# A change to a kernel

A Trainium2 kernel in raw Bass. Each change is traced through the code before it is run; then its result is given, and at the end why.

## The inputs

From the reference program:

~~~python
kernel_name = 'mk_seq_postln_d1_jaxref_r8_ee95e3'
~~~

The reference program's inputs, by name, type and shape:

~~~text
L0_attn_x: float32 [32, 256, 128]
L0_attn_ln_l_g: float32 [128]
L0_attn_ln_l_b: float32 [128]
L0_attn_ln_g_g: float32 [128]
L0_attn_ln_g_b: float32 [128]
L0_attn_wl_in: float32 [384, 128]
L0_attn_bl_in: float32 [384]
L0_attn_wl_out: float32 [128, 128]
L0_attn_bl_out: float32 [128]
L0_attn_wg_in: float32 [384, 128]
L0_attn_bg_in: float32 [384]
L0_attn_wg_out: float32 [128, 128]
L0_attn_bg_out: float32 [128]
L0_ffn_Wg: float32 [128, 8]
L0_ffn_W1: float32 [8, 128, 512]
L0_ffn_b1: float32 [8, 512]
L0_ffn_W2: float32 [8, 512, 128]
L0_ffn_b2: float32 [8, 128]
~~~

## The kernel

This version passes the check below. Parts that the changes do not touch are left out, as marked.

~~~python
from contextlib import ExitStack
import concourse.bass as bass
from concourse import mybir
F32 = mybir.dt.float32
BF16 = mybir.dt.bfloat16
U32 = mybir.dt.uint32
ALU = mybir.AluOpType
ACT = mybir.ActivationFunctionType
AX = mybir.AxisListType.X
P = 128
B, S, D = 32, 256, 128
T = B * S
NH, DH = 16, 8
SCALE = DH ** -0.5
LW = 32
EPS = 1e-5
PAIR = 2 * S
LPAIR = B * LW // PAIR
NPAIR = LPAIR + T // PAIR
LU = 2 * LPAIR
U = LU + B
AHEAD = 2
# ... lines 23 to 27 left out
NBLK = S // LW
STACKS = 4
MAXROW = MASKROW + NBLK
# ... lines 31 to 47 left out
        self.sem, self.steps, self.base, self.k = sem, steps, 0, 0
# ... lines 49 to 64 left out
def upto(p, h=1):
    return p + 2 if p > 0 else h + 1 if p == 0 else 0
def batch(u):
    return u - LU
def build(nc, x, wqkv, bqk, bv_row, ln_cols, wo, bo_row, wg, w1, b1, w2, b2,
          eye_in, tri_in, blockq_in, blockk_in, tokid_in, slot_in, prio_in, out):
    ctx = ExitStack()
    with ctx:
# ... lines 73 to 81 left out
        stack = nc.dram_tensor("stack", [U, 2, P, TERMS, S], BF16, kind="Internal").ap()
# ... lines 83 to 89 left out
def layer(nc, ctx, c, x, needed_first, needed_later, needed_last, blockq_in, blockk_in, stack, x_local, routed, out,
# ... lines 91 to 95 left out
    def sem(name):
        return ctx.enter_context(nc.semaphore(name))
# ... lines 98 to 111 left out
    block_q = sb("block_q", [NBLK, S])
    block_k = sb("block_k", [NBLK, S])
    block_qb = sb("block_qb", [NBLK, S], BF16)
    block_kb = sb("block_kb", [NBLK, S], BF16)
    nomask = sb("nomask", [NBLK, 1, S], BF16)
    qs = sb("qs", [P, STACKS, NH // 2, S], BF16)
    ks = sb("ks", [P, STACKS, NH // 2, S], BF16)
    vp = sb("vp", [P, 6, 2, NH, 32])
    prob = sb("prob", [P, 8, 2 * 2 * S])
    mx = sb("mx", [P, 2, 2, NH])
# ... lines 122 to 124 left out
    oT = sb("oT", [P, 2 * S])
    rden = sb("rden", [P, 4, 8])
    oN = sb("oN", [P, 2, D])
    turned_T = sb("turned_T", [P, 2 * S])
    xr = sb("xr", [P, 2, 2, D])
    y = sb("y", [P, 2, 2, D])
    stats = sb("stats", [P, 2, 6])
    mv = sb("mv", [P, 2, 2])
    veps = sb("veps", [P, 2, 2])
    rstd = sb("rstd", [P, 2, 2])
    scale2 = sb("scale2", [P, 2])
    row = sb("row", [P, 3, 2, ROW])
    o1 = sb("o1", [P, 2, D])
    lmax = sb("lmax", [P, 2])
    shifted = sb("shifted", [P, 2, E])
    gexp = sb("gexp", [P, 2, E])
    gsum = sb("gsum", [P, 2])
    pri = sb("pri", [P, 2, E])
    pmax = sb("pmax", [P, 2])
    mask = sb("mask", [P, 2, E], BF16)
    count = sb("count", [P, 3, E])
    loc = sb("loc", [P, 2, 2, E])
    beyond = sb("beyond", [P, 2, E])
    place = sb("place", [P, 2, E])
    locslot = sb("locslot", [P, 2, E])
    slot = sb("slot", [P, 3, 2], U32)
    ps_b = ps("ps_b", [P, 2, 2 * S])
    ps_a = ps("ps_a", [P, 3, 2 * S])
    ps_o = ps("ps_o", [P, 2 * S])
    ps_m = ps("ps_m", [P, 2 * S])
    ps_f = ps("ps_f", [P, PAIR])
    ps_m_bf = ps_m[:].bitcast(BF16)
    first_loaded = sem("first_loaded")
    later_loaded = sem("later_loaded")
    last_loaded = sem("last_loaded")
    stacks_cleared = sem("stacks_cleared")
    v_cleared = sem("v_cleared")
    pow_set = sem("pow_set")
    mask_loaded = sem("mask_loaded")
    mask_cast = sem("mask_cast")
    mask_placed = sem("mask_placed")
    scaled = sem("scaled")
    constants_set = sem("constants_set")
    bv_ordered = sem("bv_ordered")
    routing_set = sem("routing_set")
    bv_is_turned = sem("bv_is_turned")
    bv_col_ready = sem("bv_col_ready")
    bv_projected = sem("bv_projected")
    bo_ready = sem("bo_ready")
    x_loaded = [sem(f"x_loaded{b}") for b in range(3)]
    fstats_taken = sem("fstats_taken")
    fmv_ready = sem("fmv_ready")
    fvar_ready = sem("fvar_ready")
    frstd_ready = sem("frstd_ready")
    xh_ready = sem("xh_ready")
    xT_ready = sem("xT_ready")
    xg_ready = sem("xg_ready")
    projected_q = sem("projected_q")
    projected_k = sem("projected_k")
    projected_v = sem("projected_v")
    part0_q = sem("part0_q")
    part0_k = sem("part0_k")
    rest_q = sem("rest_q")
    rest_k = sem("rest_k")
    part1_ready = sem("part1_ready")
    part2_ready = sem("part2_ready")
    v_placed = sem("v_placed")
    stack_stored = [sem(f"stack_stored{b}") for b in range(4)]
    stack_loaded = [sem(f"stack_loaded{b}") for b in range(STACKS)]
    xr_loaded = [sem("xr_loaded0"), sem("xr_loaded1")]
    routed_cleared = sem("routed_cleared")
    max_scores = sem("max_scores")
    max_done = sem("max_done")
    max_split = sem("max_split")
    max_turned = sem("max_turned")
    mT_ready = sem("mT_ready")
    max_rows = [sem("max_rows0"), sem("max_rows1")]
    scores = sem("scores")
    exp_done = sem("exp_done")
    pv_done = sem("pv_done")
    oT_ready = sem("oT_ready")
# ... lines 206 to 247 left out
    def first_pair(s):
        return s // 2 + AHEAD if s % 2 == 0 and s // 2 + AHEAD < NPAIR else None
    def second_pair(s):
        return s // 2 + AHEAD if s % 2 == 1 and s // 2 + AHEAD < NPAIR else None
    def banks(p, h=None):
        if p == 0 and h == 1:
            return dict(x=ps_o[:, S:2 * S], q=ps_a[:, 0, S:2 * S], k=ps_a[:, 1, S:2 * S])
        if p == 0 and h == 0:
            return dict(x=ps_f[:, 0:S], q=ps_b[:, 0, 0:S], k=ps_b[:, 1, 0:S])
        if p < AHEAD:
            return dict(x=ps_f[:], q=ps_b[:, 0], k=ps_b[:, 1], v=ps_a[:, 2])
        return dict(x=ps_f[:], q=ps_f[:], k=ps_f[:], v=ps_f[:])
    def columns(h):
        return slice(0, PAIR) if h is None else slice(h * S, (h + 1) * S)
    def part_of(p, slot, h=None):
        first = 12 * (p % 2)
        if h is not None:
            return part[:, first + 6 * h + slot]
        return part[:, first:first + 12].rearrange("p (h t) n -> p h t n", h=2)[:, :, slot]
    def by_unit(ap, h=None):
        return ap if h is not None else ap.rearrange("p (h n) -> p h n", h=2)
    @block.sync
    def _(sp):
        def load_x(p):
            b = p % 3
            wait(sp, xh_ready, upto(p - 3))
            if kind(p):
                for t in range(4):
                    n = 4 * (4 * p + t)
                    sp.dma_start(xt[:, b, t], x[n:n + 4, 0:LW, :]).then_inc(x_loaded[b], 16)
            else:
                sp.dma_start(xt[:, b], rows(x_t, 4 * (p - LPAIR), 4).rearrange("t p d -> p t d")).then_inc(x_loaded[b], 16)
        def store_stack(u):
            p, h = u // 2, u % 2
            sp.wait_ge(part2_ready, upto(p, h))
            first = 12 * (p % 2) + 6 * h
            for t0, n, apart in ((0, 3, 3), (3, 2, 4), (5, 1, 5)):
                src = part[:, first:first + 2 * apart].rearrange("p (s t) n -> p s t n", s=2)[:, :, 0:n]
                sp.dma_start(stack[u, :, :, t0:t0 + n, :].rearrange("s c t n -> c s (t n)"),
                             src.rearrange("p s t n -> p s (t n)")).then_inc(stack_stored[u % 4], 16)
        def place_mask(b0, n):
            sp.wait_ge(stacks_cleared, 2)
            sp.wait_ge(mask_cast, 2)
            for e in range(2):
                for dst, src in ((qs, block_qb), (ks, block_kb)):
                    at = HALF * e + MASKROW
                    sp.dma_start(dst[at:at + NBLK, b0:b0 + n].rearrange("p b g n -> p (b g) n"),
                                 src[:].unsqueeze(1).to_broadcast([NBLK, n * NH // 2, S])).then_inc(mask_placed, 16)
        def load_stack(u):
            b = u % STACKS
            wait(sp, scores, 16 * (u - STACKS + 1))
            sp.wait_ge(stack_stored[u % 4], 48 * (u // 4 + 1))
            if u < STACKS:
                sp.wait_ge(stacks_cleared, 2)
            if LU <= u < LU + STACKS:
                for e in range(2):
                    at = HALF * e + MASKROW
                    sp.dma_start(qs[at:at + NBLK, b],
                                 nomask[:].to_broadcast([NBLK, NH // 2, S])).then_inc(stack_loaded[b], 16)
            for s, dst in enumerate((qs, ks)):
                src = stack[u, s].rearrange("(g e d) t n -> e (d t) g n", e=2, d=DH)
                for e in range(2):
                    sp.dma_start(dst[HALF * e:HALF * e + STACK, b], src[e]).then_inc(stack_loaded[b], 16)
        def load_xr(u):
            h = u % 2
            wait(sp, y_ready, u - 1)
            if is_local(u):
                for t in range(2):
                    sp.dma_start(xr[:, h, t], x[8 * u + 4 * t:8 * u + 4 * t + 4, 0:LW, :]).then_inc(xr_loaded[h], 16)
                return
            if u == LU:
                sp.wait_ge(y_stored[0], 32)
            if u == LU + 3:
                sp.wait_ge(y_stored[0], 64)
                sp.wait_ge(y_stored[1], 64)
            at = batch(u)
            sp.dma_start(xr[0:LW, h, 0], x_local[at]).then_inc(xr_loaded[h], 16)
            sp.dma_start(xr[LW:P, h, 0], x[at, LW:P, :]).then_inc(xr_loaded[h], 16)
            sp.dma_start(xr[:, h, 1], x[at, P:S, :]).then_inc(xr_loaded[h], 16)
        def place_max(u, half):
            sp.wait_ge(mT_ready, 2 * u + half + 1)
            for e in range(2):
                at = HALF * e + MAXROW
                sp.dma_start(qs[at:at + 3, u % STACKS, 4 * half:4 * half + 4, :],
                             mT[12 * e:12 * e + 12, half, :]).then_inc(max_rows[half], 16)
        def store_y(u):
            sp.wait_ge(y_ready, u + 1)
            for t in range(2):
                sp.dma_start(x_local[8 * u + 4 * t:8 * u + 4 * t + 4],
                             y[:, u % 2, t]).then_inc(y_stored[u % 2], 16)
        def clear_routed(k):
            sp.wait_ge(constants_set, 1)
            sp.dma_start(rows(routed, k * (T // 8), T // 8).rearrange("(p t) r -> p (t r)", p=P),
                         c["empty"][:].rearrange("p t r -> p (t r)")).then_inc(routed_cleared, 16)
        def store_o1(u):
            g = batch(u)
            sp.wait_ge(o1_ready, g + 1)
            sp.dma_start(rows(out, g, 1).rearrange("o (t p) d -> p (o t) d", p=P), o1[:]).then_inc(o1_stored, 16)
        def step(u):
            p = first_pair(u)
            if there(u):
                place_max(u, 1)
            if u % 2 == 0 and 2 < u + 2 < U:
                load_stack(u + 2)
            if u == 0:
                load_stack(3)
            if routes(u - 3):
                store_o1(u - 3)
            if there(u):
                load_xr(u)
            if there(u - 2) and is_local(u - 2):
                store_y(u - 2)
            if there(u + 1):
                place_max(u + 1, 0)
            if u % 2 == 0 and 3 < u + 3 < U:
                load_stack(u + 3)
            if p is not None and p + 2 < NPAIR:
                load_x(p + 2)
            if u % 2 == 1 and u + 3 < U:
                store_stack(u + 3)
                store_stack(u + 4)
            if LU - 1 <= u < LU + 4:
                clear_routed(2 * (u - LU) + 1 if u > LU - 1 else 0)
            if LU <= u < LU + 3:
                clear_routed(2 * (u - LU) + 2)
            if u == LU + 8:
                tail.first_weights(sp)
# ... lines 375 to 393 stand in the diff
    @block.tensor
    def _(pe):
        def turn_first(half):
            pe.wait_ge(xh_ready, upto(0, half))
            for t in range(2):
                last = nc.tensor.transpose(banks(0, half)["x"][:, t * P:(t + 1) * P], xh[:, 0, 2 * half + t], c["ident"][:])
            last.then_inc(xT_ready, 1)
        def project_first(half):
            pe.wait_ge(xg_ready, upto(0, half))
            cols = columns(half)
            nc.tensor.matmul(banks(0, half)["q"], c["wqkv"][:, kind(0), 0:D], xg[:, cols],
                             start=True, stop=True).then_inc(projected_q, 1)
            nc.tensor.matmul(banks(0, half)["k"], c["wqkv"][:, kind(0), D:2 * D], xg[:, cols],
                             start=True, stop=True).then_inc(projected_k, 1)
        def turn_x(p, half):
            if half == 0:
                pe.wait_ge(xh_ready, upto(p))
                pe.wait_ge(xg_ready, upto(min(p, AHEAD) - 1))
                if p > AHEAD:
                    pe.wait_ge(v_placed, p)
            for t in (2 * half, 2 * half + 1):
                last = nc.tensor.transpose(banks(p)["x"][:, t * P:(t + 1) * P], xh[:, p % 2, t], c["ident"][:])
            if half == 1:
                last.then_inc(xT_ready, 1)
        def project_in(p, what, half):
            if half == 0:
                pe.wait_ge(xg_ready, upto(p))
                if what == "q" and p < AHEAD:
                    pe.wait_ge(rest_q, upto(p - 1))
                if what == "k":
                    pe.wait_ge(rest_k if p < AHEAD else rest_q, upto(p - 1) if p < AHEAD else upto(p))
                if what == "v":
                    wait(pe, v_placed if p < AHEAD else rest_k, p if p < AHEAD else upto(p))
            bank = banks(p)[what]
            w = c["wqkv"][:, kind(p)]
            if what == "v":
                for t in (2 * half, 2 * half + 1):
                    last = nc.tensor.matmul(bank[:, t * D:(t + 1) * D], xg[:, t * P:(t + 1) * P], w[:, 2 * D:3 * D],
                                            start=True, stop=True)
                if half == 1:
                    last.then_inc(projected_v, 1)
            elif what == "q":
                last = nc.tensor.matmul(bank[:, half * S:(half + 1) * S], w[:, 0:D], xg[:, half * S:(half + 1) * S],
                                        start=True, stop=True)
                if half == 1:
                    last.then_inc(projected_q, 1)
            else:
                last = nc.tensor.matmul(bank[:, half * S:(half + 1) * S], w[:, D:2 * D], xg[:, half * S:(half + 1) * S],
                                        start=True, stop=True)
                if half == 1:
                    last.then_inc(projected_k, 1)
        def turn_bv():
            pe.wait_ge(bv_ordered, 1)
            for k in range(2):
                last = nc.tensor.transpose(ps_m[:, k * D:(k + 1) * D], bv_turned[:, k], c["ident"][:])
            last.then_inc(bv_is_turned, 1)
        def project_bv():
            pe.wait_ge(bv_col_ready, 1)
            pe.wait_ge(later_loaded, 16 * len(needed_later))
            for k in range(2):
                last = nc.tensor.matmul(ps_m[:, k * D:(k + 1) * D], bv_col[:, k * D:(k + 1) * D], c["wo"][:, k],
                                        start=True, stop=True)
            last.then_inc(bv_projected, 1)
        def max_pass(u, hp, e, qt):
            b = u % STACKS
            if hp == 0 and e == 0 and qt == 0:
                extra = 0 if u < LU else 32
                pe.wait_ge(stack_loaded[b], 64 * (u // STACKS + 1) + extra)
                if u == 0:
                    pe.wait_ge(mask_placed, 64)
                if u == 2:
                    pe.wait_ge(mask_placed, 128)
            n = 16 * u + 2 * hp + e
            if qt == 0:
                wait(pe, max_done, n - 2)
                if n == 0:
                    pe.wait_ge(rest_k, upto(0))
                if n == 2:
                    pe.wait_ge(v_placed, AHEAD)
            keys = slice(qt * P, (qt + 1) * P) if is_local(u) else slice(0, S)
            half = slice(HALF * e, HALF * e + KMAX)
            ins = nc.tensor.matmul(ps_a[:, n % 3, qt * S:qt * S + keys.stop - keys.start],
                                   qs[half, b, hp, qt * P:(qt + 1) * P],
                                   ks[half, b, hp, keys], start=True, stop=True)
            if qt == 1:
                ins.then_inc(max_scores, 1)
        def exp_pass(u, hp, e, kt):
            if kt == 0:
                if e == 1 and hp % 4 == 0:
                    pe.wait_ge(max_rows[hp // 4], 32 * (u + 1))
                if e == 1 and u == 0 and hp == 0:
                    pe.wait_ge(rest_k, upto(AHEAD - 1))
                wait(pe, exp_done, 16 * u + 2 * hp - e)
            n = P if is_local(u) else S
            queries = slice(kt * P, (kt + 1) * P) if is_local(u) else slice(0, S)
            half = slice(HALF * e, HALF * e + KEXP)
            ins = nc.tensor.matmul(ps_b[:, 1 - e, kt * n:(kt + 1) * n],
                                   ks[half, u % STACKS, hp, kt * P:(kt + 1) * P],
                                   qs[half, u % STACKS, hp, queries], start=True, stop=True)
            if kt == 1:
                ins.then_inc(scores, 1)
        def score_half(u, hp, e):
            n = 8 * u + hp + LEAD
            for t in range(2):
                if there(u):
                    exp_pass(u, hp, 1 - e, t)
                if there(n // 8):
                    max_pass(n // 8, n % 8, e, t)
        def p_v(u, q, kt):
            if q == 0 and kt == 0:
                wait(pe, oT_ready, u)
                pe.wait_ge(v_placed, u // 2 + 1)
# ... lines 506 to 563 left out
        def fill(u, hp):
            first, second = first_pair(u), second_pair(u)
# ... lines 566 to 574 left out
            if hp == 1:
# ... lines 576 to 583 left out
                if first is not None:
                    turn_x(first, 0)
                    turn_x(first, 1)
            if hp == 2:
                if second is not None:
# ... lines 589 to 596 left out
            if hp == 3:
# ... lines 598 to 605 left out
                if first is not None:
                    project_in(first, "q", 0)
            if hp == 4:
# ... lines 609 to 614 left out
                if there(u - 1):
                    turn_oN(u - 1)
                if routes(u - 2):
                    turn_x1(u - 2)
                if first is not None:
                    project_in(first, "q", 1)
            if hp == 5:
                if there(u):
                    p_v(u, 1, 0)
                if routes(u - 2):
                    logits(u - 2)
                if there(u - 1):
                    project(u - 1)
            if hp == 6 and there(u):
                p_v(u, 1, 1)
                p_v(u, 2, 0)
            if hp == 7:
                if there(u):
                    p_v(u, 2, 1)
                if first is not None:
                    project_in(first, "k", 0)
                    project_in(first, "k", 1)
        pe.wait_ge(first_loaded, 16 * len(needed_first))
        turn_first(0)
        turn_first(1)
        pe.wait_ge(scaled, 1)
        project_first(0)
        project_first(1)
        project_in(0, "v", 0)
        project_in(0, "v", 1)
        for p in range(1, AHEAD):
            for half in range(2):
                turn_x(p, half)
            for what in "qkv":
                for half in range(2):
                    project_in(p, what, half)
        for n in range(LEAD):
# ... lines 652 to 660 stand in the diff
                turn_max(0, 0)
        for u in range(U + 3):
            for hp in range(8):
                score_half(u, hp, 0)
                score_half(u, hp, 1)
                fill(u, hp)
        pe.wait_ge(exp_done, 16 * U)
        pe.wait_ge(max_done, 16 * U)
        pe.wait_ge(oT_ready, U)
        pe.wait_ge(v_placed, NPAIR)
        tail.tensor(pe)
    @block.scalar
    def _(act):
        def scale_shift(p, h=None):
            act.wait_ge(xT_ready, upto(p, 1 if h is None else h))
            wait(act, projected_v, p)
            k = 2 * kind(p)
            nc.scalar.activation(xg[:, columns(h)], banks(p, h)["x"], ACT.Identity, scale=c["ln"][:, k:k + 1],
                                 bias=c["ln"][:, k + 1:k + 2]).then_inc(xg_ready, 1)
        def first_part_q(p, h=None):
            act.wait_ge(projected_q, upto(p, 1 if h is None else h))
            wait(act, stack_stored[(2 * p) % 4], 48 * (p // 2))
            wait(act, stack_stored[(2 * p + 1) % 4], 48 * (p // 2))
            nc.scalar.activation(part_of(p, 0, h), by_unit(banks(p, h)["q"], h), ACT.Identity,
                                 bias=bq_scaled[:, kind(p):kind(p) + 1]).then_inc(part0_q, 1)
        def first_part_k(p, h=None):
            act.wait_ge(projected_k, upto(p, 1 if h is None else h))
            nc.scalar.activation(part_of(p, 5, h), by_unit(banks(p, h)["k"], h), ACT.Identity,
                                 bias=c["bqk"][:, kind(p), 1:2]).then_inc(part0_k, 1)
        def second_part(p, h=None):
            act.wait_ge(rest_q, upto(p, 1 if h is None else h))
            act.wait_ge(rest_k, upto(p, 1 if h is None else h))
            first = 12 * (p % 2)
            halves = slice(0, 2) if h is None else slice(h, h + 1)
            nc.scalar.copy(part[:, first:first + 12].rearrange("p (h s t) n -> p s h t n", h=2, s=2)[:, :, halves, 1],
                           rest[:].rearrange("p s (h n) -> p s h n", h=2)[:, :, halves]).then_inc(part1_ready, 1)
        def place_v(p, h):
            act.wait_ge(projected_v, p + 1)
            wait(act, v_cleared, 3)
            if p >= AHEAD:
                wait(act, pv_done, 4 * (2 * p + h - 5))
            src = banks(p)["v"][:, 2 * h * D:2 * (h + 1) * D].rearrange("p (k u g j d) -> p (k u) g j d", k=2, u=2, g=2, j=4)
            dst = vp[:, (2 * p + h) % 6].rearrange("p k (u g j) w -> p (k u) g j w", g=2, j=4)
            for g in range(2):
                last = nc.scalar.copy(dst[:, :, g, :, 16 * g:16 * g + DH], src[:, :, g])
# ... lines 706 to 725 left out
        def copy_turned(u):
            first, end = (0 if there(u - 1) else S), (2 * S if routes(u - 2) else S)
# ... lines 728 to 733 left out
            nc.scalar.copy(turned_T[:, first:end], ps_m[:, first:end]).then_inc(turned_copied, 1)
# ... lines 735 to 757 left out
        def step(u):
            first, second = first_pair(u), second_pair(u)
# ... lines 760 to 762 left out
            if second is not None:
# ... lines 764 to 772 left out
            if first is not None:
                scale_shift(first)
            if second is not None:
# ... lines 776 to 780 left out
            if second is not None:
# ... lines 782 to 792 left out
            if first is not None:
                first_part_q(first)
            if second is not None:
# ... lines 796 to 807 left out
        for name, src in needed_first.items():
            act.dma_start(c[name][:], src).then_inc(first_loaded, 16)
# ... lines 810 to 812 left out
        for name, src in needed_later.items():
            act.dma_start(c[name][:], src).then_inc(later_loaded, 16)
# ... lines 815 to 826 left out
        for p in range(1, AHEAD):
# ... lines 828 to 839 left out
    def _(dve):
        def input_stats(p, tiles):
            if tiles[0] == 0:
                dve.wait_ge(x_loaded[p % 3], x_count(p))
            for t in tiles:
                last = nc.vector.bn_stats(fstats[:, t], xt[:, p % 3, t])
            if tiles[-1] == 3:
                last.then_inc(fstats_taken, 1)
        def input_variance(p):
            dve.wait_ge(fstats_taken, p + 1)
            wait(dve, xh_ready, upto(p - 2))
            for t in range(4):
                last = nc.vector.bn_aggr(fmv[:, p % 2, t], fstats[:, t])
            last.then_inc(fmv_ready, 1)
            dve.wait_ge(fmv_ready, p + 1)
            wait(dve, frstd_ready, p)
            nc.vector.tensor_scalar(fveps[:], fmv[:, p % 2, :, 1], EPS, None, ALU.add).then_inc(fvar_ready, 1)
        def take_rest_q(p, h=None):
            dve.wait_ge(part0_q, upto(p, 1 if h is None else h))
            wait(dve, part2_ready, upto(p - 1))
            nc.vector.scalar_tensor_tensor(out=by_unit(rest[:, 0, columns(h)], h), in0=by_unit(banks(p, h)["q"], h),
                                           scalar=bq_scaled[:, kind(p):kind(p) + 1],
                                           in1=part_of(p, 0, h), op0=ALU.add, op1=ALU.subtract).then_inc(rest_q, 1)
        def take_rest_k(p, h=None):
            dve.wait_ge(part0_k, upto(p, 1 if h is None else h))
            wait(dve, part2_ready, upto(p - 1))
            nc.vector.scalar_tensor_tensor(out=by_unit(rest[:, 1, columns(h)], h), in0=by_unit(banks(p, h)["k"], h),
                                           scalar=c["bqk"][:, kind(p), 1:2],
                                           in1=part_of(p, 5, h), op0=ALU.add, op1=ALU.subtract).then_inc(rest_k, 1)
        def normalize_first(p, halves):
            dve.wait_ge(frstd_ready, p + 1)
            for h in halves:
# ... lines 872 to 874 left out
                if p == 0 or h == 1:
                    last.then_inc(xh_ready, 1)
        def third_first(p, h=None):
            dve.wait_ge(part1_ready, upto(p, 1 if h is None else h))
            for s, (slot1, slot2) in enumerate(((1, 2), (4, 3))):
                last = nc.vector.tensor_tensor(part_of(p, slot2, h), by_unit(rest[:, s, columns(h)], h), part_of(p, slot1, h),
                                               ALU.subtract)
            last.then_inc(part2_ready, 1)
# ... lines 883 to 915 left out
        def norm_o(u):
            dve.wait_ge(rden_ready, u + 1)
            wait(dve, oN_turned, u)
            nc.vector.tensor_tensor(oN[:].rearrange("p t (g d) -> p (t g) d", d=DH).rearrange("p (a g) d -> p a g d", a=4),
                                    turned[:, :, :, 0:DH],
                                    rden[:].unsqueeze(3).to_broadcast([P, 4, 8, DH]), ALU.mult).then_inc(o_normed, 1)
        lg = ps_m[:, S:S + 2 * E].rearrange("p (t e) -> p t e", t=2)
        def logit_max(u):
            dve.wait_ge(logits_ready, batch(u) + 1)
            nc.vector.reduce_max(lmax[:], lg, axis=AX).then_inc(lmax_ready, 1)
        def shift_logits(u):
            g = batch(u)
            dve.wait_ge(lmax_ready, g + 1)
            nc.vector.tensor_tensor(shifted[:], lg, lmax[:].unsqueeze(2).to_broadcast([P, 2, E]),
                                    ALU.subtract).then_inc(logits_read, 1)
        def priorities(u):
            dve.wait_ge(logits_read, batch(u) + 1)
            nc.vector.scalar_tensor_tensor(out=pri[:], in0=shifted[:], scalar=0.0, in1=c["prio"][:],
                                           op0=ALU.is_ge, op1=ALU.mult).then_inc(pri_ready, 1)
        def top_priority(u):
            dve.wait_ge(pri_ready, batch(u) + 1)
            nc.vector.reduce_max(pmax[:], pri[:], axis=AX).then_inc(pmax_ready, 1)
        def expert_mask(u):
            g = batch(u)
            dve.wait_ge(pmax_ready, g + 1)
            wait(dve, places_ready, g)
            nc.vector.tensor_tensor(mask[:], pri[:], pmax[:].unsqueeze(2).to_broadcast([P, 2, E]),
                                    ALU.is_equal).then_inc(mask_ready, 1)
        def gate_sum(u):
            dve.wait_ge(gexp_ready, batch(u) + 1)
            nc.vector.reduce_sum(gsum[:], gexp[:], axis=AX).then_inc(gsum_ready, 1)
        def gate(u):
            g = batch(u)
            dve.wait_ge(gsum_ready, g + 1)
            nc.vector.reciprocal(row[:, g % 3, :, D], gsum[:]).then_inc(gate_ready, 1)
        def pick_slot(u):
            g = batch(u)
            dve.wait_ge(places_ready, g + 1)
            wait(dve, scattered[g % 3], 32 * (g // 3))
            nc.vector.reduce_max(slot[:, g % 3], locslot[:], axis=AX).then_inc(slot_ready, 1)
# ... lines 956 to 962 stand in the diff
            if at == (0, 1) and routes(u - 3):
                expert_mask(u - 3)
            if at == (1, 0) and routes(u - 3):
                gate_sum(u - 3)
            if at == (1, 1) and routes(u - 3):
                gate(u - 3)
            if at == (2, 0):
# ... lines 970 to 976 stand in the diff
                    norm_o(u - 1)
            if at == (4, 0) and late is not None:
                input_variance(late)
            if at == (5, 0) and early is not None:
                input_stats(early, (0, 1))
            if at == (5, 1) and u == LU:
                dve.wait_ge(last_loaded, 16 * len(needed_last))
                nc.vector.tensor_copy(c["base"][:, 1], c["slot0"][:, 0])
                nc.vector.tensor_copy(c["tri_bf"][:], c["tri"][:]).then_inc(routing_set, 1)
            if at == (5, 1) and routes(u - 3):
                pick_slot(u - 3)
            if at == (6, 0) and first is not None:
                take_rest_q(first)
            if at == (6, 1):
                if there(u - 1):
                    add_residual(u - 1)
                if routes(u - 2):
                    logit_max(u - 2)
            if at == (7, 0):
                if routes(u - 2):
                    shift_logits(u - 2)
                if routes(u - 1):
                    statistics(u - 1)
            if at == (7, 1):
                if routes(u - 2):
                    priorities(u - 2)
                if routes(u - 1):
                    mean_variance(u - 1)
        nc.vector.memset(c["powm"][:], -0.5).then_inc(pow_set, 1)
        nc.vector.memset(ks[:].bitcast(F32), TWO_MINUS_ONES).then_inc(stacks_cleared, 1)
        nc.vector.memset(nomask[:].bitcast(U32), 0).then_inc(stacks_cleared, 1)
        dve.wait_ge(mask_loaded, 32)
        nc.vector.tensor_copy(block_qb[:], block_q[:]).then_inc(mask_cast, 1)
        nc.vector.tensor_copy(block_kb[:], block_k[:]).then_inc(mask_cast, 1)
        input_stats(0, (0, 1, 2, 3))
        input_variance(0)
        dve.wait_ge(first_loaded, 16 * len(needed_first))
        nc.vector.tensor_scalar(bq_scaled[:], c["bqk"][:, :, 0], SCALE, None, ALU.mult)
        nc.vector.tensor_scalar(c["wqkv"][:, :, 0:D], c["wqkv"][:, :, 0:D], SCALE, None, ALU.mult).then_inc(scaled, 1)
        normalize_first(0, (0, 1))
        input_stats(1, (0, 1, 2, 3))
        input_variance(1)
        take_rest_q(0, 0)
        take_rest_k(0, 0)
        take_rest_q(0, 1)
        third_first(0, 0)
        take_rest_k(0, 1)
        third_first(0, 1)
        normalize_first(1, (0, 1))
        dve.wait_ge(v_cleared, 1)
        for g in range(2):
            dst = vp[:].rearrange("p c k (u g j) w -> p (c k u) g j w", g=2, j=4)
            nc.vector.memset(dst[:, :, g, :, 16 * g + DH:16 * g + DH + 1], 1.0).then_inc(v_cleared, 1)
# ... lines 1030 to 1038 stand in the diff
                last = nc.vector.tensor_copy(
# ... lines 1040 to 1053 stand in the diff
            for hp in range(8):
                n = 8 * u + hp + LEAD
                for e in range(2):
                    fill(u, hp, e)
                    if there(n // 8):
                        take_max(n // 8, n % 8, e)
        tail.vector(dve)
    @block.gpsimd
    def _(pool):
        def input_deviation(p):
            pool.wait_ge(fvar_ready, p + 1)
            wait(pool, xh_ready, upto(p - 1))
            nc.gpsimd.tensor_tensor(frstd[:], fveps[:], c["powm"][:, 0:4], ALU.pow).then_inc(frstd_ready, 1)
        def normalize_input(p):
            pool.wait_ge(frstd_ready, p + 1)
            wait(pool, xT_ready, upto(p - 2))
            for t in range(4):
                last = nc.gpsimd.tensor_scalar(xh[:, p % 2, t], xt[:, p % 3, t], fmv[:, p % 2, t, 0:1],
                                               frstd[:, t:t + 1], ALU.subtract, ALU.mult)
            last.then_inc(xh_ready, 1)
        def third_part(p):
            pool.wait_ge(part1_ready, upto(p))
            for s, (slot1, slot2) in enumerate(((1, 2), (4, 3))):
                last = nc.gpsimd.tensor_tensor(part_of(p, slot2), by_unit(rest[:, s]), part_of(p, slot1), ALU.subtract)
            last.then_inc(part2_ready, 1)
        def split_max(u, half):
            pool.wait_ge(max_done, 16 * u + 8 * half + 8)
            wait(pool, max_turned, 2 * u + half - 1)
            src = mx[:, u % 2, :, 8 * half:8 * half + 8].rearrange("p t (e g) -> p t e g", e=2)
            r, part = mrest[:, half].rearrange("p t (e g) -> p t e g", e=2), mpart[:, half]
            split_chain.start(2 * u + half)
            split_chain.link(pool, nc.gpsimd.tensor_copy(part[:, :, :, 0], src))
            split_chain.link(pool, nc.gpsimd.tensor_tensor(r, src, part[:, :, :, 0], ALU.subtract))
            split_chain.link(pool, nc.gpsimd.tensor_copy(part[:, :, :, 1], r))
            split_chain.end()
            nc.gpsimd.tensor_tensor(part[:, :, :, 2], r, part[:, :, :, 1], ALU.subtract).then_inc(max_split, 1)
        def bias_residual(u):
            h = u % 2
# ... lines 1092 to 1097 left out
            nc.gpsimd.tensor_tensor(xr[:, h], xr[:, h], c["bo"][:, 1 if is_local(u) else 0].unsqueeze(1).to_broadcast([P, 2, D]),
# ... lines 1099 to 1115 left out
            for t in range(2):
                last = nc.gpsimd.tensor_scalar(row[:, g % 3, t, 0:D], y[:, u % 2, t], mv[:, t, 0:1], rstd[:, 0, t:t + 1],
                                               ALU.subtract, ALU.mult)
            last.then_inc(x1_ready, 1)
        def queue_places(u):
            g = batch(u)
            pool.wait_ge(counts_copied, g + 1)
            if g == 0:
                pool.wait_ge(routing_set, 1)
            b = c["base"]
            place_chain.start(g)
            place_chain.link(pool, nc.gpsimd.tensor_tensor(loc[:], count[:, 0:2].unsqueeze(1).to_broadcast([P, 2, 2, E]),
                                                           b[:].unsqueeze(2).to_broadcast([P, 2, 2, E]), ALU.add))
            place_chain.link(pool, nc.gpsimd.tensor_scalar(beyond[:], loc[:, 0], CAP + 0.5, NOWHERE, ALU.is_gt, ALU.mult))
            place_chain.link(pool, nc.gpsimd.tensor_tensor(place[:], loc[:, 1], beyond[:], ALU.add))
            nc.gpsimd.tensor_tensor(locslot[:], place[:], mask[:], ALU.mult).then_inc(places_ready, 1)
            place_chain.link(pool, nc.gpsimd.tensor_tensor(b[:], b[:], count[:, 2:3].to_broadcast([P, 2, E]), ALU.add))
            place_chain.end()
        def scatter(u):
            g = batch(u)
            if g == 0:
                pool.wait_ge(routed_cleared, 16 * 8)
            pool.wait_ge(slot_ready, g + 1)
            pool.wait_ge(gate_ready, g + 1)
            pool.wait_ge(row_numbered, g + 1)
            for t in range(2):
                pool.indirect_dma_start(out=routed, out_offset=bass.IndirectOffsetOnAxis(ap=slot[:, g % 3, t:t + 1], axis=0),
                                        in_=row[:, g % 3, t, :], in_offset=None, bounds_check=T - 1,
                                        oob_is_err=False).then_inc(scattered[g % 3], 16)
        def step(u):
            first, second = first_pair(u), second_pair(u)
            if routes(u - 2):
                deviation(u - 2)
                norm_rows(u - 2)
            if there(u + 1):
                split_max(u + 1, 0)
            if there(u - 1):
# ... lines 1153 to 1159 stand in the diff
                third_part(second)
            if there(u + 1):
                split_max(u + 1, 1)
            if routes(u - 3):
                scatter(u - 3)
        nc.gpsimd.memset(vp[:], 0.0).then_inc(v_cleared, 1)
        pool.wait_ge(pow_set, 1)
        input_deviation(0)
# ... lines 1168 to 1177 stand in the diff
        tail.gpsimd(pool)
class Programs:
    def __init__(self, first_weights, sync, tensor, scalar, vector, gpsimd):
        self.first_weights, self.sync, self.tensor = first_weights, sync, tensor
        self.scalar, self.vector, self.gpsimd = scalar, vector, gpsimd
def experts(nc, ctx, c, weights, routed, out, routed_scattered, default_stored, lent):
    w1, b1, w2, b2 = weights
    routed_t = routed.rearrange("(n p) r -> n p r", p=P)
    out_rows = out.rearrange("b s d -> (b s) d")
    def sb(name, shape, dt=F32):
        return ctx.enter_context(nc.sbuf_tensor(name, shape, dt))
    def sem(name):
        return ctx.enter_context(nc.semaphore(name))
    w1_sb = sb("w1_sb", [P, 2, F])
    w2_sb = sb("w2_sb", [P, 2, FT, D])
    b1_sb = sb("b1_sb", [P, 2, FT])
    b2_sb = sb("b2_sb", [P, 2, D])
    rows_sb = sb("rows_sb", [P, 4, CT, ROW])
    xT = sb("xT", [P, 2, CH])
    xb = sb("xb", [P, 2, CT, D])
    z = sb("z", [P, 2, CT, D])
    stats = sb("e_stats", [P, CT, 6])
    mv = sb("e_mv", [P, 2, CT, 2])
    quarter = sb("e_quarter", [P, 2, CT])
    root = sb("e_root", [P, 2, CT])
    inverse = sb("e_inverse", [P, 2, CT])
    other = sb("e_other", [P, 2, CT])
    sd = sb("e_sd", [P, 2, CT])
    rstd = sb("e_rstd", [P, 2, CT])
    set_root = sb("set_root", [P, 8])
    res = sb("res", [P, 4, CT, D])
    dest = sb("dest", [P, 4, CT], U32)
    hT = lent["hT"][:].rearrange("p a b -> p (a b)")[:, 0:2 * FT * CH].rearrange("p (k f n) -> p k f n", k=2, f=FT)
    ps_x, ps_h, ps_y = lent["ps_x"], lent["ps_h"], lent["ps_y"]
    w_loaded = [sem("w_loaded0"), sem("w_loaded1")]
    rows_loaded = [sem(f"rows_loaded{h}") for h in range(4)]
    rows_turned = sem("rows_turned")
# ... lines 1215 to 1232 left out
    def load_w(sp, e, ie, he):
# ... lines 1234 to 1237 left out
        sp.dma_start(b2_sb[:, he], rows(b2, e, 1).to_broadcast([P, D])).then_inc(w_loaded[he], 16)
# ... lines 1239 to 1404 left out
def kernel(**inputs):
# ... lines 1406 to 1417 left out
    same = blk[None, :] == np.arange(NBLK)[:, None]
# ... lines 1419 to 1446 left out
~~~

## The check

Each version is built for the chip and then run in the instruction-level simulator with its race detector on. The run must end, and the outputs must be finite and agree with the reference within bounds. A version can fail by a data race, a semaphore race, a deadlock, NaN or inf, wrong values, a read of memory that it has not written, or a refusal by the build. The simulator fills memory that was never written with NaN and refuses most reads of bytes that still belong to an earlier tile.

## Change 1, to the kernel above

~~~diff
--- before.py
+++ after.py
@@ -375,19 +375,19 @@
         load_x(0)
         load_x(1)
         place_mask(0, 2)
+        load_x(2)
+        load_x(3)
+        place_mask(2, 2)
         store_stack(0)
         load_stack(0)
         store_stack(1)
         load_stack(1)
-        load_x(2)
         store_stack(2)
         store_stack(3)
         for name, src in needed_last.items():
             sp.dma_start(c[name][:], src).then_inc(last_loaded, 16)
         place_max(0, 0)
-        place_mask(2, 2)
         load_stack(2)
-        load_x(3)
         for u in range(U + 3):
             step(u)
         tail.sync(sp)
@@ -652,9 +652,9 @@
             for t in range(2):
                 max_pass(n // 8, n % 8, 0, t)
                 max_pass(n // 8, n % 8, 1, t)
-            if n == 0:
+            if n == 1:
                 turn_bv()
-            if n == 2:
+            if n == 3:
                 project_bv()
             if n == 6:
                 pe.wait_ge(bo_ready, 1)
@@ -956,7 +956,7 @@
         def fill(u, hp, e):
             first, second = first_pair(u), second_pair(u)
             early = second + 2 if second is not None and second + 2 < NPAIR else None
-            late = first + 1 if first is not None and first + 1 < NPAIR else None
+            late = first + 1 if first is not None and AHEAD + 1 < first + 1 < NPAIR else None
             at = (hp, e)
             if at == (0, 0) and routes(u - 3):
                 top_priority(u - 3)
@@ -970,7 +970,7 @@
                 if second is not None:
                     take_rest_k(second)
                 if late is not None:
-                    input_stats(late, (2, 3) if late > AHEAD + 1 else (0, 1, 2, 3))
+                    input_stats(late, (2, 3))
             if at == (3, 0):
                 if there(u - 1):
                     invert_denominators(u - 1)
@@ -1030,9 +1030,8 @@
         nc.vector.tensor_copy(c["ident_bf"][:], c["ident"][:])
         nc.vector.memset(c["ones_bf"][:], 1.0)
         nc.vector.memset(c["base"][:, 0], 0.0)
-        take_rest_q(1)
-        take_rest_k(1)
-        third_first(1)
+        input_stats(AHEAD, (0, 1, 2, 3))
+        input_variance(AHEAD)
         dve.wait_ge(later_loaded, 16 * len(needed_later))
         for k in range(2):
             for n in range(2):
@@ -1040,14 +1039,16 @@
                     bv_turned[:, k, 64 * n:64 * n + 64].rearrange("p (j g d) -> p j g d", j=4, g=2),
                     c["bv"][:, k, 64 * n:64 * n + 64].rearrange("p (g j d) -> p j g d", g=2, j=4))
         last.then_inc(bv_ordered, 1)
+        take_rest_q(1)
+        input_stats(AHEAD + 1, (0, 1, 2, 3))
+        take_rest_k(1)
+        input_variance(AHEAD + 1)
+        third_first(1)
         for n in range(LEAD):
             if n == 5:
                 dve.wait_ge(bv_projected, 1)
                 nc.vector.tensor_tensor(c["bo"][:], ps_m[:, 0:2 * D].rearrange("p (k d) -> p k d", k=2), c["bo"][:],
                                         ALU.add).then_inc(bo_ready, 1)
-            if n == 6:
-                input_stats(AHEAD, (0, 1, 2, 3))
-                input_variance(AHEAD)
             for e in range(2):
                 take_max(n // 8, n % 8, e)
         for u in range(U + 3):
@@ -1153,7 +1154,7 @@
                 bias_residual(u - 1)
             if routes(u - 3):
                 queue_places(u - 3)
-            if first is not None and first + 1 < NPAIR:
+            if first is not None and AHEAD + 1 < first + 1 < NPAIR:
                 input_deviation(first + 1)
                 normalize_input(first + 1)
             if second is not None:
@@ -1168,10 +1169,10 @@
         input_deviation(1)
         nc.gpsimd.memset(c["empty"][:, :, 0:D + 1], 0.0)
         nc.gpsimd.memset(c["empty"][:, :, D + 1:ROW], NOWHERE).then_inc(constants_set, 1)
+        for p in (AHEAD, AHEAD + 1):
+            input_deviation(p)
+            normalize_input(p)
         split_max(0, 0)
-        input_deviation(2)
-        pool.wait_ge(xh_ready, upto(1))
-        normalize_input(2)
         split_max(0, 1)
         for u in range(U + 3):
             step(u)
~~~

### Trace

1. Hunks in order.
   - SP start: `load_x(2)`, `load_x(3)`, `place_mask(2, 2)` move up, ahead of the stack stores. Touched: `xt`, `x_loaded`, mask rows of `qs`/`ks`, `mask_placed`.
   - PE: `turn_bv` moves from n = 0 to 1 and `project_bv` from 2 to 3 (`ps_m`, `bv_is_turned`, `bv_projected`).
   - DVE `fill`: `late` now needs `AHEAD + 1 < first + 1`, and its stats are always tiles (2, 3).
   - DVE prologue: stats and variance of pairs 2 and 3 are placed around `bv_turned` and the rests of pair 1. The n == 6 block goes.
   - Pool `step`: the same lower bound as `late`.
   - Pool prologue: deviation and normalization of pairs 2 and 3 precede `split_max(0, 0)`. A wait on `xh_ready` goes.

2. Constants. PAIR = 512, LPAIR = 32·32/512 = 2, NPAIR = 2 + 8192/512 = 18, LU = 4, U = 36, AHEAD = 2. `upto(0)` = 2, `upto(1)` = 3, `upto(2)` = 4. `first_pair(0)` = 2, `second_pair(1)` = 2, `first_pair(2)` = 3.

3. SP, `load_x`. Can `load_x(3)` block the stack stores for ever? It runs `wait(sp, xh_ready, upto(p - 3))`, that is xh_ready >= 2. Both increments come from `normalize_first(0, (0, 1))` on DVE. That needs `x_loaded[0]`, `first_loaded`, `mask_loaded`, and Pool's deviation of pair 0, which waits for `pow_set`. None of the printed waits needs an SP instruction after `load_x(3)`; `load_x(0)` is earlier. The overwrite of `xt[:, 0]` is ordered by the same wait, since pair 0 has been normalized. `x_loaded[0]` is safe too: its first-batch wait stands before `normalize_first(0)` on DVE. These loads close.

4. SP, `place_mask`. Each call runs e in 0..1 and two destinations, so four DMAs, each `.then_inc(mask_placed, 16)`: 64 per call. The two calls write different buffers, `b0:b0 + n` = 0:2 and then 2:4. PE waits in `max_pass`: at u == 0 `pe.wait_ge(mask_placed, 64)`, at u == 2 `pe.wait_ge(mask_placed, 128)`. The first wait means "buffers 0 and 1 hold their mask rows" only if nothing from the second call can count before the first call's four DMAs all have.

5. What kept the calls apart before? The second call stood behind `place_max(0, 0)`, which runs `sp.wait_ge(mT_ready, 1)`. That value follows from the first maxima, which come from `max_pass` at u = 0, which comes after the PE wait for 64. So the second four DMAs could be issued only once the first 64 had arrived and the wait had been passed.

6. What keeps them apart now? Between the calls stand `load_x(2)` (waits for `upto(-1)` = 0) and `load_x(3)` (waits for xh_ready >= 2). By step 3, xh_ready reaches 2 through DVE and Pool work that never waits on `mask_placed`. `place_mask(2, 2)` itself waits only on `stacks_cleared` and `mask_cast`, already at 2 for the first call. All eight DMAs may therefore be in flight on one semaphore.

7. Does the SP queue order their completions? The Trainium skill's page on DMA states that completion is not FIFO per issuing engine. It also warns that two DMAs in flight on one semaphore let the later one's engine completions fill the count of an earlier wait. Here three DMAs of the first call plus one of the second give 64, and so do mixed partial counts. With HWDGE, engines that a DMA does not use are counted at once, which makes an early count easier still.

8. Does another wait on PE cover the missing DMA before u = 0 reads `qs[half, b, hp, ...]` and `ks[half, b, hp, keys]`? The line before is `pe.wait_ge(stack_loaded[b], 64)`. It counts `load_stack(0)`, which writes rows `HALF * e:HALF * e + STACK` and is issued after the masks, but no SP wait between them is on `mask_placed`. `rest_k` and `v_placed` concern other engines' work. So the wait for 64 is ambiguous, and the mask rows it was to guard may still be in flight when the matmul reads them. This is a semaphore race, with a data race on mask rows as its consequence.

9. PE, bias transposes. `turn_bv` in loop n = 1 follows max passes 2 and 3, which need `v_placed` 2 and `max_done` 0 and 1. DVE reaches `take_max` for n = 0 after `bv_ordered`, so that closes. `project_bv` at n = 3 follows passes 6 and 7, needing `max_done` 5, DVE's n = 2. DVE asks for `bv_projected` only at n = 5, and PE asks for `bo_ready` at n = 6 after `max_done` 11 at n = 6. No cycle appears there. ScalarE's place for `bv_col` relative to `place_v(1, ...)` is in left-out lines, so whether ScalarE waits for `bv_is_turned` before raising `v_placed` to 2 cannot be settled from the printed text.

10. DVE prologue, pair 2. `input_stats(2)` waits for `x_loaded[2]`, issued early now. `input_variance(2)` waits for xh_ready 2 and frstd_ready 2, the latter from Pool's `input_deviation(1)`, which precedes the new loop. Pair 3: `input_variance(3)` waits for xh_ready 3 (the third increment, from `normalize_first(1)`) and frstd_ready 3, given by Pool's `input_deviation(2)`. That one needs fvar_ready 3, already issued by DVE. No cycle.

11. Pool prologue. The removed `pool.wait_ge(xh_ready, upto(1))` is repeated inside `input_deviation(2)`, as `upto(p - 1)` = 3. Then `normalize_input(2)` needs xT_ready 2, and overwrites `xh[:, 0]` after its transposes. `input_deviation(3)` needs xh_ready 4, from Pool's own previous normalization, so `frstd` is not overwritten under a reader. `normalize_input(3)` needs xT_ready 3, raised by PE's `turn_x(1, 1)` before the max loop. Its xh_ready value of 5 comes after 4 from the same engine, so `turn_x(2)` waiting for 4 stays sound.

12. DVE, later waits. `take_rest_q(1)` now follows the wait on `later_loaded`; those DMAs are issued on ScalarE before its pair-1 loop, so DVE does not hold them back. `third_first(1)` still precedes `take_max`.

13. Steady loop. At u = 0, first + 1 = 3 fails 3 < 3, so pair 3 is not redone. At u = 1, `early` = 4 takes tiles (0, 1); at u = 2, first = 3 and `late` = 4 takes (2, 3). Pool's bound is identical, so it makes pair 4 at u = 2. At u = 30, first = 17 and 18 < 18 fails, so both stop together. Every pair from 4 to 17 is covered once.

14. Weighing. Pair scheduling is consistent. The left-out ScalarE order leaves a small chance of a hang. The fault shown in full is `mask_placed`: the wait for 64 can be met by the second call's increments on the very first max pass, with no schedule-independent order to prevent it. The race detector is expected to report that before any value matters.

Verdict before the run: it fails with a semaphore race (chance of passing: 12 in 100).

### Result

The version failed with a semaphore race.

~~~text
SemaphoreRace: PE (I-1037) waits for semaphore $108 mask_placed >= 64, which can be met by SP (I-62) (incremented it to 16), SP (I-63) (incremented it to 32), SP (I-64) (incremented it to 48), SP (I-65) (incremented it to 64) and also by SP (I-71) (incremented it to 80), SP (I-72) (incremented it to 96), SP (I-73) (incremented it to 112), SP (I-74) (incremented it to 128): on hardware the wait may pass after either.
~~~

## Trying a fix

Step 8 found this: the message's I-62 to I-65 are the four DMAs of `place_mask(0, 2)`, I-71 to I-74 those of `place_mask(2, 2)`. The wait for 64 counts half of eight. Waiting for all 128 keeps the early placement, which a later call would undo.

~~~diff
--- before.py
+++ after.py
@@ -461,5 +461,5 @@
                 pe.wait_ge(stack_loaded[b], 64 * (u // STACKS + 1) + extra)
                 if u == 0:
-                    pe.wait_ge(mask_placed, 64)
+                    pe.wait_ge(mask_placed, 128)
                 if u == 2:
                     pe.wait_ge(mask_placed, 128)
~~~

Eight DMAs give exactly 128, so no partial count meets the wait. The second call depends on `xh_ready` 2, `stacks_cleared` and `mask_cast`, none of which needs a max pass, so no cycle arises. The wait at u == 2 becomes redundant. The remaining risk is the left-out ScalarE order: `turn_bv` now follows a wait for `v_placed` 2, and a copy of `bv_col` placed before `place_v` of pair 1 would hang. That order is unlikely. Chance of passing: 83 in 100.

The patched version passed the check.

The pass confirms that waiting for the full 128 removes the ambiguous count; the patched version was not run on a chip. It cures the fault with more order than needed: pass `u == 0` also waits for the mask rows of buffers 2 and 3, which are first read at `u == 2` and `u == 3`, so that overlap is given up. The forecast's doubt about ScalarE was a guess at left-out lines, and the run did not hang.

## Why change 1 failed

A wait for part of a semaphore's total is sound if the uncounted increments are ordered after the wait, or after the increments that it counts. The message reports a case in which neither holds, and the Trainium skill's page on DMA warns of two DMAs in flight on one semaphore. Before the change, the second call stood behind `place_max(0, 0)`, whose `mT_ready` follows the first max passes (part of that chain is left out).

With `NBLK` = 256 // 32 = 8 rows, that page gives k of at most 8, so each DMA counts at least 8 immediately: eight issued DMAs can reach 64 before any mask lands.

On a chip. Whether the chip reads stale masks is not run: the strongly ordered `stack_loaded` increments may cover them, depending on `STACK`, which is not printed.

The trace in hindsight. Steps 4 to 7 decided it, and they hold: 64 per call, the lost `mT_ready` barrier, and two loads between the calls whose waits separate nothing. The recount agrees: `NPAIR` 18, `upto(0)` 2, four DMAs per call, `late` = 4 at u = 2.

Step 8's data race on mask rows was not reported, and strong ordering behind `stack_loaded` was not considered there.

Step 9 left ScalarE's order open on left-out lines. The patched version changes only the count awaited on `mask_placed`, so its pass settles the hang doubt in the simulator.

To carry over. When a DMA batch moves earlier past a wait, check whether it shares a completion semaphore with an earlier batch. An intermediate count is sound only if the later batch is ordered after the wait for that count, or after the increments that the wait counts. Otherwise wait for the full total or separate the semaphores.
